# A change to a kernel

A Trainium2 kernel in raw Bass. Each change is traced through the code before it is run; then its result is given, and at the end why.

## The inputs

From the reference program:

~~~python
kernel_name = 'mk_xattn_ffn_d1_seqx_r4_f78b94'
~~~

The reference program's inputs, by name, type and shape:

~~~text
x: float32 [4, 512, 256]
ctx_1024: float32 [4, 1024, 256]
mask_BxS2_ik0: int32 [4, 1024]
L0_xattn_w_q: float32 [256, 256]
L0_xattn_w_k: float32 [256, 256]
L0_xattn_w_v: float32 [256, 256]
L0_xattn_w_o: float32 [256, 256]
L0_ffn_ln1_weight: float32 [256]
L0_ffn_ln1_bias: float32 [256]
L0_ffn_ln2_weight: float32 [256]
L0_ffn_ln2_bias: float32 [256]
L0_ffn_qkv_weight: float32 [384, 256]
L0_ffn_proj_weight: float32 [256, 256]
L0_ffn_router_weight: float32 [8, 256]
L0_ffn_moe_w1: float32 [8, 256, 512]
L0_ffn_moe_w2: float32 [8, 512, 256]
~~~

## The kernel

This version passes the check below. Parts that the changes do not touch are left out, as marked.

~~~python
import numpy as np
import concourse.bass as bass
from concourse import mybir
from contextlib import ExitStack
F32 = mybir.dt.float32
F32R = mybir.dt.float32r
BF16 = mybir.dt.bfloat16
I32 = mybir.dt.int32
ALU = mybir.AluOpType
ACT = mybir.ActivationFunctionType
AX = mybir.AxisListType
P = 128
B, SQ, SK, D = 4, 512, 1024, 256
H, DK = 16, 16
KC = D // P
QT, KT = SQ // P, SK // P
NT = B * QT
EPS = 1e-5
MASKED = -10000.0
HH = H // 2
UNITS = 2 * B
CD = D // HH
QUADS = 2 * UNITS
GROUPS = QUADS * KT
PIECE_RUNS = ((0, 3), (1, 2), (2, 1))
R_MASK = sum(n for _, n in PIECE_RUNS) * DK
R_MAX = R_MASK + 2
R_ALL = R_MAX + 3
MASK_PARTS = (-39936.0, -64.0)
assert sum(MASK_PARTS) == MASKED * DK ** 0.5
def attention_jobs():
    def proj(b):
        jobs = [("xT", b)] + [("q", b, j) for j in range(QT)] + [("trq", b)]
        for g in range(2):
            jobs += [("kv", b, g * 4 + j) for j in range(4)] + [("trk", b, g)]
        return jobs
    def maxes(quad):
        return [("max", quad, h, qt) for h in range(4) for qt in range(QT)] + [("mxt", quad)]
    cost = {"xT": 1.5, "q": .85, "kv": 1.4, "trq": 2., "trk": 2., "max": 1.13, "mxt": 2.}
    before = proj(0) + maxes(0)
    places = [[] for _ in range(GROUPS)]
    for b in range(B):
        work = maxes(4 * b + 1)
        if b + 1 < B:
            coming = proj(b + 1)[1:]
            second = maxes(4 * b + 2)
            work += second[:4] + coming[:10] + second[4:] + coming[10:] + maxes(4 * b + 3) + maxes(4 * b + 4)
        else:
            work += maxes(4 * b + 2) + maxes(4 * b + 3)
        first = max(32 * b - LEAD, 0)
        last = 32 * b + 32 - LEAD if b + 1 < B else GROUPS - 8 - LEAD
        total, spent = sum(cost[j[0]] for j in work), 0.0
        for j in work:
            places[first + int(spent / total * (last - first))].append(j)
            spent += cost[j[0]]
    for quad in range(QUADS - 1):
        places[8 * quad + 9].append(("out", quad))
    for b in range(B - 1):
        places[32 * b + 3].insert(0, ("xT", b + 1))
        places[32 * b + 33].append(("oT", b))
        places[32 * b + 34].insert(0, ("oP", b))
    after = [("out", QUADS - 1), ("oT", B - 1), ("oP", B - 1)]
    jobs = before + [j for now in places for j in now] + after
    index = {j: n for n, j in enumerate(jobs)}
    for b in range(B - 1):
        assert index[("oT", b)] < index[("oP", b)] < index.get(("xT", b + 2), len(jobs))
        assert index[("xT", b + 1)] < index[("q", b + 1, 0)] and index[("xT", b + 1)] < index[("out", 4 * b)]
    return index, before, places, after
LEAD = 4
def cross_attention(nc, ctx, io, xt, wide, narrow, values):
    index, before, places, after = attention_jobs()
    jobs = sorted(index, key=index.get)
    def sb(name, shape, dt):
        return ctx.enter_context(nc.sbuf_tensor(name, shape, dt))
    def sem(name):
        return ctx.enter_context(nc.semaphore(name))
# ... lines 77 to 81 left out
    mcol_i = sb("mcol_i", [P, B * KT], I32)
    mcol = sb("mcol", [P, B * KT], F32)
    kcos = sb("kcos", [P, 2, KT, CD], F32)
    ksin = sb("ksin", [P, 2, KT, CD], F32)
    mcoef = sb("mcoef", [2 * B, 1], F32)
    mrow = sb("mrow", [2 * B, SK], BF16)
# ... lines 88 to 99 left out
    pieces = sb("pieces", [P, 2, 3, KC, 512], BF16)
    rest = sb("rest", [P, KC, 512], F32)
# ... lines 102 to 106 left out
    NP = 7
    probs = sb("probs", [P, NP, SQ], F32)
    wraw = {w: probs[:, n, :].rearrange("p (k d) -> p k d", k=KC) for n, w in enumerate("qkvo")}
    mrow_i = probs[0:2 * B, 4:6, :].rearrange("r a n -> r (a n)").bitcast(I32)
# ... lines 111 to 116 left out
    q_dram = nc.dram_tensor("q_pieces", [B, 3, KC, P, SQ], BF16, kind="Internal").ap()
    m_dram = nc.dram_tensor("m_pieces", [QUADS, 4, 3, SQ], BF16, kind="Internal").ap()
    k_dram = nc.dram_tensor("k_pieces", [B, 3, KC, P, SK], BF16, kind="Internal").ap()
    x_in = [sem(f"x_in{b}") for b in range(B)]
    w_in, tab_in, c_in = sem("w_in"), sem("tab_in"), sem("c_in")
# ... lines 122 to 125 left out
    w_split, c_high, c_split, mask_set = sem("w_split"), sem("c_high"), sem("c_split"), sem("mask_set")
    var_set, std_set, xn_set, values_prepared = sem("var_set"), sem("std_set"), sem("xn_set"), sem("values_prepared")
    dve_step = sem("dve_step")
    pe_done, dve_done, act_done, pool_done = sem("pe_done"), sem("dve_done"), sem("act_done"), sem("pool_done")
    score_ready, exp_done, pv_done, outT_set = sem("score_ready"), sem("exp_done"), sem("pv_done"), sem("outT_set")
    STACK = 16 * (2 * len(PIECE_RUNS) + 1)
    SPLIT = ("xT", "trq", "trk", "mxt", "oT")
    ACT_KINDS = SPLIT + ("kv",)
    POOL_KINDS = ("q", "kv", "trq", "trk")
    PIECED = ("trq", "trk")
    def act_count(n):
        return sum(j[0] in ACT_KINDS for j in jobs[:n + 1])
    def pool_count(n):
        return sum(j[0] in POOL_KINDS for j in jobs[:n + 1])
    def last_before(n, kinds):
        return max((m for m in range(n) if jobs[m][0] in kinds), default=-1)
    high_context = {("trk", b, 1): 2 * b + 2 for b in range(B - 1)}
    high_context |= {("mxt", max(4 * b - 1, 0)): 2 * b + 3 for b in range(B - 1)}
    def tile_number(j):
        return j[1] * (QT + KT) + (j[2] if j[0] == "q" else QT + j[2])
    def transposed_by(tile):
        b, r = divmod(tile, QT + KT)
        return index[("trq", b) if r < QT else ("trk", b, (r - QT) // 4)]
    def piece_job(j):
        return 3 * j[1] + (0 if j[0] == "trq" else 1 + j[2])
    def pieces_stored(last, i):
        return sum(t % 2 == i for t in range(last + 1))
    block = ctx.enter_context(nc.Block())
    @block.sync
    def _(sp):
        def load_x(b):
            sp.dma_start(xt[:, QT * b:QT * b + QT, :],
                         io["x"][SQ * b:SQ * b + SQ, :].rearrange("(t p) d -> p t d", p=P)).then_inc(x_in[b], 16)
        def load_context(i):
            if i > 0:
                sp.wait_ge(c_split, i)
            sp.dma_start(craw[:, :, :], io["ctxT"][:, 512 * i:512 * i + 512].rearrange("(k p) t -> p k t", p=P)).then_inc(c_in, 16)
        def load_stack(u):
            b, c = divmod(u, 2)
            if u >= 3:
                sp.wait_ge(score_ready, 64 * (u - 2))
            row = 0
            for piece, n in PIECE_RUNS:
                rows = slice(row, row + DK * n)
                sp.dma_start(qst[u % 3][rows, :, :].rearrange("r h t -> r (h t)"),
                             q_dram[b, piece, c].rearrange("(d h) t -> d (h t)", h=HH)
                             .unsqueeze(0).to_broadcast([n, DK, HH * SQ])).then_inc(stack_in[u % 3], 16)
                sp.dma_start(kst[u % 3][rows, :, :].rearrange("r h t -> r (h t)"),
                             k_dram[b, 0:n, c].rearrange("a (d h) t -> a d (h t)", h=HH)).then_inc(stack_in[u % 3], 16)
                row += DK * n
            sp.dma_start(kst[u % 3][R_MASK:R_MAX, :, :],
                         mrow[2 * b:2 * b + 2, :].unsqueeze(1).to_broadcast([2, HH, SK])).then_inc(stack_in[u % 3], 16)
        def load_max_rows(quad):
            u, h = quad // 2, 4 * (quad % 2)
            sp.wait_ge(dve_done, index[("mxt", quad)] + 1)
            sp.dma_start(m_dram[quad], mxp[:, :, :]).then_inc(maxrow_out, 16)
            sp.wait_ge(maxrow_out, 16 * (quad + 1))
            if quad >= 2:
                sp.wait_ge(score_ready, 32 * (quad - 2) + 1)
            sp.dma_start(qst[u % 3][R_MAX:R_ALL, h:h + 4, :], m_dram[quad].rearrange("h a t -> a h t")).then_inc(maxrow_in[quad % 2], 16)
        def store_pieces(j):
            sp.wait_ge(pool_done, pool_count(index[j]))
            dst = q_dram[j[1]] if j[0] == "trq" else k_dram[j[1]][:, :, :, 512 * j[2]:512 * j[2] + 512]
            sp.dma_start(dst.rearrange("a c p t -> p (a c) t"),
                         pieces[:, piece_job(j) % 2, :, :, :].rearrange("p a c t -> p (a c) t")).then_inc(pieces_out[piece_job(j) % 2], 16)
        def stacks(b):
            store_pieces(("trq", b))
            store_pieces(("trk", b, 0))
            store_pieces(("trk", b, 1))
            for i in range(2):
                sp.wait_ge(pieces_out[i], 16 * pieces_stored(3 * b + 2, i))
            load_stack(2 * b)
            load_stack(2 * b + 1)
        load_x(0)
        load_context(0)
        for dst, name in ((ident[:, :], "ident"), (mcol_i[:, :], "mask_col"), (mrow_i, "mask_row"), (mcoef[:, :], "mask_coef")):
            sp.dma_start(dst, io[name]).then_inc(tab_in, 16)
        sp.dma_start(cos[:, :, :], io["cos"]).then_inc(tab_in, 16)
        sp.dma_start(sin[:, :, :], io["sin"]).then_inc(tab_in, 16)
        for b in range(1, B):
            load_x(b)
        load_context(1)
        load_context(2)
        sp.wait_ge(ones_in, 6 * 16)
        sp.wait_ge(mask_set, 1)
        stacks(0)
        load_max_rows(0)
        load_context(3)
        for b in range(B):
            load_max_rows(4 * b + 1)
            load_max_rows(4 * b + 2)
            if b + 1 < B:
                stacks(b + 1)
                if b + 2 < B:
                    load_context(2 * b + 4)
                load_max_rows(4 * b + 3)
                if b + 2 < B:
                    load_context(2 * b + 5)
                load_max_rows(4 * b + 4)
        load_max_rows(QUADS - 1)
    @block.gpsimd
    def _(pool):
        nc.gpsimd.memset(ones[:, :], 1.0).then_inc(ones_set, 1)
        for i in range(3):
            for st, n in ((qst[i], HH), (kst[i], 2 * HH)):
                pool.wait_ge(ones_set, 1)
                pool.dma_start(st[R_MASK:R_ALL, :, :].rearrange("r h (a n) -> r (h a) n", n=512),
                               ones[0:R_ALL - R_MASK, :].unsqueeze(1).to_broadcast([R_ALL - R_MASK, n, 512])).then_inc(ones_in, 16)
        def split_context(i):
            part = slice(512 * (i % 2), 512 * (i % 2) + 512)
            pool.wait_ge(c_high, i + 1)
            nc.gpsimd.tensor_tensor(c_lo[:, :, part], craw[:, :, :], c_hi[:, :, part].bitcast(F32), ALU.subtract).then_inc(c_split, 1)
        split_context(0)
        split_context(1)
        for i in range(2):
            nc.gpsimd.memset(vaug[i][:, :, :, DK:DK + 1], 1.0).then_inc(values_prepared, 1)
        def job(j):
            n, kind = index[j], j[0]
            if kind not in POOL_KINDS:
                if j in high_context:
                    split_context(high_context[j])
                return
            pool.wait_ge(dve_done, n + 1)
            if kind in ("q", "kv"):
                r = tile_number(j)
                nc.gpsimd.tensor_tensor(roped[:, r % 8, :], roped[:, r % 8, :], rope_b[:, r % 2, :], ALU.add).then_inc(pool_done, 1)
                return
            i = piece_job(j) % 2
            nc.gpsimd.tensor_tensor(pieces[:, i, 2, :, :], rest[:, :, :], pieces[:, i, 1, :, :], ALU.subtract).then_inc(pool_done, 1)
            if j in high_context:
                split_context(high_context[j])
        for j in jobs:
            job(j)
    @block.scalar
    def _(act):
        for w in "qkvo":
            act.dma_start(wraw[w], io["w" + w].rearrange("(k p) n -> p k n", p=P)).then_inc(w_in, 16)
        for i, tiles in enumerate((slice(0, QT), slice(QT, NT))):
            act.wait_ge(var_set, i + 1)
            nc.scalar.activation(std[:, tiles], varc[:, tiles], ACT.Sqrt).then_inc(std_set, 1)
        def job(j):
            n, kind = index[j], j[0]
            if kind not in ACT_KINDS:
                return
            act.wait_ge(pe_done, n + 1)
            src = wide[n % 2]
            if kind == "kv":
                b, kt = j[1:]
                if kt == 0:
                    if b < 2:
                        act.wait_ge(values_prepared, 3)
                    else:
                        act.wait_ge(pv_done, 32 * (b - 1))
                nc.scalar.activation(vaug[b % 2][:, kt, :, 0:DK],
                                     src[:, 1, 0:D].rearrange("p (h d) -> p h d", h=H), ACT.Copy).then_inc(act_done, 1)
                return
            if kind in ("xT", "oT"):
                m = last_before(n, ("q", "oP"))
                if m >= 0:
                    act.wait_ge(pe_done, m + 1)
                dst, src = xT_hi[:, :, :], src[:, :, :]
            elif kind in ("trq", "trk"):
                if piece_job(j) >= 2:
                    act.wait_ge(pieces_out[piece_job(j) % 2], 16 * (piece_job(j) // 2))
                dst, src = pieces[:, piece_job(j) % 2, 0, :, :], src[:, :, :]
            else:
                if j[1] > 0:
                    act.wait_ge(maxrow_out, 16 * j[1])
                dst, src = mxp[:, 0, :], src[0:4, 0, :]
            nc.scalar.activation(dst, src, ACT.Copy).then_inc(act_done, 1)
        def exponential(g, hq):
            n = 4 * g + hq
            act.wait_ge(score_ready, n + 1)
            if n >= NP:
                act.wait_ge(pv_done, (n - NP) // 4 + 1)
            nc.scalar.activation(probs[:, n % NP, :], narrow[n % 3][:, :], ACT.Exp, scale=DK ** -0.5).then_inc(exp_done, 1)
        def take_out(quad):
            act.wait_ge(pv_done, 8 * (quad + 1))
            if quad >= 1:
                act.wait_ge(pe_done, index[("out", quad - 1)] + 1)
            nc.scalar.activation(outT[:, :], values[:, :], ACT.Copy).then_inc(outT_set, 1)
        for j in before:
            job(j)
        for g in range(GROUPS):
            now = places[g]
            exponential(g, 0)
            exponential(g, 1)
            for j in now[0:1]:
                job(j)
            exponential(g, 2)
# ... lines 316 to 326 left out
    def _(dve):
        steps = [0]
        def step(ins):
            steps[0] += 1
            ins.then_inc(dve_step, 1)
        def settle():
            dve.wait_ge(dve_step, steps[0])
        nc.vector.memset(values[:, :], 0.0).then_inc(values_prepared, 1)
        def statistics(batches):
            for b in batches:
                dve.wait_ge(x_in[b], 16)
                for t in range(QT * b, QT * b + QT):
                    step(nc.vector.bn_stats(stats[:, t, :], xt[:, t, :]))
            settle()
            tiles = slice(QT * batches[0], QT * batches[-1] + QT)
            for t in range(tiles.start, tiles.stop):
                step(nc.vector.bn_aggr(mv[:, t, :], stats[:, t, :]))
            settle()
            nc.vector.tensor_scalar_add(varc[:, tiles], mv[:, tiles, 1], EPS).then_inc(var_set, 1)
        def deviations(i, tiles):
            dve.wait_ge(std_set, i + 1)
            step(nc.vector.reciprocal(rstd[:, tiles], std[:, tiles]))
            settle()
        def split_weight(w):
            step(nc.vector.tensor_copy(w_hi[w][:, :, :], wraw[w]))
            settle()
            nc.vector.tensor_tensor(w_lo[w][:, :, :], wraw[w], w_hi[w][:, :, :].bitcast(F32), ALU.subtract).then_inc(w_split, 1)
        def key_tables(b):
            for out, table in ((kcos, cos), (ksin, sin)):
                step(nc.vector.tensor_tensor(out[:, b % 2, :, :], table[:, :, :],
                                             mcol[:, KT * b:KT * b + KT].unsqueeze(2).to_broadcast([P, KT, CD]), ALU.mult))
        def normalise(b):
            for t in range(QT):
                nc.vector.tensor_scalar(xn[:, t, :], xt[:, QT * b + t, :], mv[:, QT * b + t, 0:1],
                                        rstd[:, QT * b + t:QT * b + t + 1], ALU.subtract, ALU.mult).then_inc(xn_set, 1)
        def high_part(i):
            b, g = divmod(i, 2)
            dve.wait_ge(c_in, 16 * (i + 1))
            if b > 0:
                dve.wait_ge(pe_done, index[("kv", b - 1, 4 * g + 3)] + 1)
            nc.vector.tensor_copy(c_hi[:, :, 512 * g:512 * g + 512], craw[:, :, :]).then_inc(c_high, 1)
        statistics([0])
        dve.wait_ge(w_in, 64)
        split_weight("q")
        deviations(0, slice(0, QT))
        normalise(0)
        high_part(0)
        split_weight("k")
        split_weight("v")
        statistics(list(range(1, B)))
        dve.wait_ge(tab_in, 96)
        step(nc.vector.tensor_scalar(mcol[:, :], mcol_i[:, :], 0.0, None, ALU.not_equal))
        nc.vector.tensor_scalar(mrow[:, :], mrow_i, 0.0, mcoef[:, 0:1], ALU.is_equal, ALU.mult).then_inc(mask_set, 1)
        high_part(1)
        settle()
        key_tables(0)
        split_weight("o")
        deviations(1, slice(QT, NT))
        def job(j):
            n, kind = index[j], j[0]
            slot = wide[n % 2]
            dve.wait_ge(pe_done, n + 1)
            if kind in SPLIT:
                dve.wait_ge(act_done, act_count(n))
            if kind in PIECED or kind == "mxt":
                m = last_before(n, PIECED)
                if m >= 0:
                    dve.wait_ge(pool_done, pool_count(m))
            if kind in ("xT", "oT"):
                nc.vector.tensor_tensor(xT_lo[:, :, :], slot[:, :, :], xT_hi[:, :, :].bitcast(F32), ALU.subtract).then_inc(dve_done, 1)
                if kind == "xT" and j[1] + 1 < B:
                    key_tables(j[1] + 1)
                if j == ("xT", 0):
                    normalise(1)
                elif kind == "oT" and j[1] + 2 < B:
                    normalise(j[1] + 2)
            elif kind in ("q", "kv"):
                r = tile_number(j)
                if r >= 2:
                    before_last = [m for m in range(n) if jobs[m][0] in ("q", "kv")][-2]
                    dve.wait_ge(pool_done, pool_count(before_last))
                    if r >= 8:
                        dve.wait_ge(pe_done, transposed_by(r - 8) + 1)
# ... lines 410 to 420 left out
                nc.vector.tensor_tensor(rot, swapped, s.rearrange("p (i two) -> p i two", two=2)
                                        .unsqueeze(3).to_broadcast([P, CD // 2, 2, HH]), ALU.mult).then_inc(dve_done, 1)
            elif kind in ("trq", "trk"):
                part = pieces[:, piece_job(j) % 2, :, :, :]
                step(nc.vector.tensor_tensor(rest[:, :, :], slot[:, :, :], part[:, 0, :, :], ALU.subtract))
                settle()
                nc.vector.tensor_copy(part[:, 1, :, :], rest[:, :, :]).then_inc(dve_done, 1)
            elif kind == "mxt":
                left = rest[0:4, 0, :]
# ... lines 430 to 432 left out
                settle()
                nc.vector.tensor_tensor(mxp[:, 2, :], left, mxp[:, 1, :], ALU.subtract).then_inc(dve_done, 1)
            elif kind == "max":
                quad, h, qt = j[1:]
                if quad >= 2 and h == 0 and qt == 0:
                    dve.wait_ge(pe_done, index[("mxt", quad - 2)] + 1)
                nc.vector.tensor_reduce(mx[quad % 2][:, 4 * qt + h:4 * qt + h + 1], slot[:, :, :], axis=AX.XY, op=ALU.max,
                                        negate=True).then_inc(dve_done, 1)
            elif kind == "out":
                b, first = j[1] // 4, 64 * (j[1] % 4)
                if b > 0 and first == 0:
                    dve.wait_ge(pe_done, index[("oT", b - 1)] + 1)
                if j[1] > 0:
                    dve.wait_ge(dve_done, index[("out", j[1] - 1)] + 1)
                o = slot[:, 0, :].rearrange("p (q h e) -> p q h e", q=QT, e=32)
                step(nc.vector.reciprocal(rec[:, :].rearrange("p (q h e) -> p q h e", q=QT, e=1), o[:, :, :, DK:DK + 1]))
                settle()
                nc.vector.tensor_tensor(attn[:, :, first:first + 64].rearrange("p q (h d) -> p q h d", d=DK), o[:, :, :, 0:DK],
                                        rec[:, :].rearrange("p (q h e) -> p q h e", q=QT, e=1).to_broadcast([P, QT, 4, DK]),
                                        ALU.mult).then_inc(dve_done, 1)
            elif kind == "oP":
                b = j[1]
                xb = xt[:, QT * b:QT * b + QT, :]
                nc.vector.tensor_tensor(xb, slot[:, :, :].rearrange("p k (t d) -> p (k t) d", d=D), xb, ALU.add).then_inc(dve_done, 1)
        for j in jobs:
            job(j)
            if j in high_context:
                high_part(high_context[j])
    @block.tensor
    def _(pe):
        pe.wait_ge(tab_in, 96)
        pe.wait_ge(values_prepared, 3)
        def project(out, hi, lo, t, w, cols=slice(0, D)):
            for i, (a, c) in enumerate(((hi, w_hi[w]), (hi, w_lo[w]), (lo, w_hi[w]))):
                for k in range(KC):
                    last = nc.tensor.matmul(out, a[:, k, P * t:P * t + P], c[:, k, cols],
                                            start=(i, k) == (0, 0), stop=(i, k) == (2, KC - 1))
            return last
        def job(j):
            n, kind = index[j], j[0]
            slot = wide[n % 2]
            if n >= 2:
                pe.wait_ge(dve_done, n - 1)
                if jobs[n - 2][0] == "kv":
                    pe.wait_ge(act_done, act_count(n - 2))
            if kind == "xT":
                pe.wait_ge(xn_set, QT * (j[1] + 1))
                for k in range(KC):
                    for t in range(QT):
                        last = nc.tensor.transpose(slot[:, k, P * t:P * t + P], xn[:, t, P * k:P * k + P], ident[:, :])
            elif kind == "q":
                if j[2] == 0:
                    m = index[("xT", j[1])]
                    pe.wait_ge(dve_done, m + 1)
                    pe.wait_ge(w_split, 1)
                last = project(slot[:, 0, 0:D], xT_hi, xT_lo, j[2], "q")
            elif kind == "kv":
                if j[2] == 0:
                    pe.wait_ge(c_split, j[1] + 1)
                    pe.wait_ge(w_split, 3)
                project(slot[:, 0, 0:D], c_hi, c_lo, j[2], "k")
                last = project(slot[:, 1, 0:D], c_hi, c_lo, j[2], "v")
            elif kind in ("trq", "trk"):
                b = j[1]
                first = (QT + KT) * b + (0 if kind == "trq" else QT + 4 * j[2])
                pe.wait_ge(pool_done, pool_count(last_before(n, ("q", "kv"))))
                for k in range(KC):
                    for t in range(4):
                        last = nc.tensor.transpose(slot[:, k, P * t:P * t + P], roped[:, (first + t) % 8, P * k:P * k + P], ident[:, :])
            elif kind == "max":
                quad, h, qt = j[1:]
                u, h = quad // 2, 4 * (quad % 2) + h
                if h == 0 and qt == 0:
                    pe.wait_ge(stack_in[u % 3], STACK * (u // 3 + 1))
                for k in range(2):
                    last = nc.tensor.matmul(slot[:, k, :], qst[u % 3][0:R_MAX, h, P * qt:P * qt + P],
                                            kst[u % 3][0:R_MAX, h, 512 * k:512 * k + 512], start=True, stop=True)
            elif kind == "mxt":
                pe.wait_ge(dve_done, n)
                for qt in range(QT):
                    last = nc.tensor.transpose(slot[0:4, 0, P * qt:P * qt + P], mx[j[1] % 2][:, 4 * qt:4 * qt + 4], ident[:, :])
            elif kind == "out":
                pe.wait_ge(outT_set, j[1] + 1)
                for qt in range(QT):
                    last = nc.tensor.transpose(slot[:, 0, P * qt:P * qt + P], outT[:, P * qt:P * qt + P], ident[:, :])
            elif kind == "oT":
                pe.wait_ge(dve_done, index[("out", 4 * j[1] + 3)] + 1)
                for k in range(KC):
                    for t in range(QT):
                        last = nc.tensor.transpose(slot[:, k, P * t:P * t + P], attn[:, t, P * k:P * k + P], ident[:, :])
            elif kind == "oP":
                pe.wait_ge(dve_done, index[("oT", j[1])] + 1)
                pe.wait_ge(w_split, 4)
                for t in range(QT):
                    last = project(slot[:, t // 2, D * (t % 2):D * (t % 2) + D], aT_hi, aT_lo, t, "o")
            last.then_inc(pe_done, 1)
        def score(g, hq):
            u, quad, kt = g // 16, g // 8, g % 8
            n, h = 4 * g + hq, 4 * (quad % 2) + hq
            if kt == 0 and hq == 0:
                pe.wait_ge(maxrow_in[quad % 2], 16 * (quad // 2 + 1))
            if n >= 3:
                pe.wait_ge(exp_done, n - 2)
            nc.tensor.matmul(narrow[n % 3][:, :], kst[u % 3][0:R_ALL, h, P * kt:P * kt + P],
                             qst[u % 3][0:R_ALL, h, :], start=True, stop=True).then_inc(score_ready, 1)
        def weigh(g):
            b, kt = g // 32, g % 8
            pe.wait_ge(exp_done, 4 * g + 4)
            if g % 32 == 0:
                pe.wait_ge(act_done, act_count(index[("kv", b, KT - 1)]))
            if kt == 0 and g > 0:
                pe.wait_ge(outT_set, g // 8)
            for hq in range(4):
                h = 4 * (g // 8 % 4) + hq
                last = nc.tensor.matmul(values[32 * hq:32 * hq + DK + 1, :], vaug[b % 2][:, kt, h, :], probs[:, (4 * g + hq) % NP, :],
                                        start=kt == 0, stop=kt == KT - 1)
            last.then_inc(pv_done, 1)
# ... lines 550 to 568 left out
E_, F, EH = 8, 512, 4
FC = F // P
REP = H // EH
QKV = D + 2 * EH * DK
LEAST = -3.4028234663852886e38
def expert_weights(nc, ctx, io):
    def sb(name, shape, dt):
        return ctx.enter_context(nc.sbuf_tensor(name, shape, dt))
    class Weights:
# ... lines 578 to 582 left out
        arrived = ctx.enter_context(nc.semaphore("expert_arrived"))
        split = ctx.enter_context(nc.semaphore("expert_split"))
        step = ctx.enter_context(nc.semaphore("expert_step"))
    return Weights
def load_expert(sp, nc, W, io, e):
    if e > 0:
        sp.wait_ge(W.split, e)
    sp.dma_start(W.raw1[:, :, :], io["w1"][e].rearrange("(k p) f -> p k f", p=P)).then_inc(W.arrived, 16)
    sp.dma_start(W.raw2[:, :, :], io["w2"][e].rearrange("(k p) d -> p k d", p=P)).then_inc(W.arrived, 16)
def split_expert(pool, nc, W, e):
    i = e % 2
    pool.wait_ge(W.arrived, 32 * (e + 1))
    nc.gpsimd.tensor_copy(W.w1_hi[i][:, :, :], W.raw1[:, :, :]).then_inc(W.step, 1)
    nc.gpsimd.tensor_copy(W.w2_hi[i][:, :, :], W.raw2[:, :, :]).then_inc(W.step, 1)
    pool.wait_ge(W.step, 2 * (e + 1))
    nc.gpsimd.tensor_tensor(W.w1_lo[i][:, :, :], W.raw1[:, :, :], W.w1_hi[i][:, :, :].bitcast(F32), ALU.subtract)
    nc.gpsimd.tensor_tensor(W.w2_lo[i][:, :, :], W.raw2[:, :, :], W.w2_hi[i][:, :, :].bitcast(F32), ALU.subtract).then_inc(W.split, 1)
def attention_and_router(nc, ctx, io, xt, y2_hi, y2_lo, gates, W, wide, narrow, values):
    def sb(name, shape, dt):
        return ctx.enter_context(nc.sbuf_tensor(name, shape, dt))
    def sem(name):
        return ctx.enter_context(nc.semaphore(name))
# ... lines 605 to 627 left out
    which = sb("which", [P, NT, 8], mybir.dt.uint32)
# ... lines 629 to 637 left out
    dve_step = sem("dve_step2")
    def turn_full(turn):
        return 2 * min(turn + 1, 4) + max(0, min(turn + 1 - 4, 4)) + 2 * max(0, turn + 1 - 8)
# ... lines 641 to 644 left out
    def _(sp):
        sp.dma_start(ident[:, :], io["ident"]).then_inc(const_in, 16)
        sp.dma_start(lncol[:, :, :], io["lncol"]).then_inc(const_in, 16)
        sp.dma_start(iota[:, :], io["iota"]).then_inc(const_in, 16)
        for n, (name, raw, _, _) in enumerate(weights):
            if n > 0:
                sp.wait_ge(w_split, n)
            sp.dma_start(raw, io[name].rearrange("(k p) n -> p k n", p=P)).then_inc(wraw_in, 16)
        for e in range(2):
            load_expert(sp, nc, W, io, e)
    @block.gpsimd
    def _(pool):
        for e in range(2):
            split_expert(pool, nc, W, e)
        pool.wait_ge(x2_set, 1)
        nc.gpsimd.tensor_tensor(xt[:, :, :], xt[:, :, :], h0[:, :, :], ALU.add).then_inc(residual_set, 1)
    @block.scalar
    def _(act):
        def roots(k):
            act.wait_ge(var_set, k + 1)
            nc.scalar.activation(std[:, :], varc[:, :], ACT.Sqrt).then_inc(std_set, 1)
        def apply_affine(turn):
            which_norm = 0 if turn < 4 else 1
            act.wait_ge(transposed, turn + 1)
            if turn > 0:
                act.wait_ge(parts_set, turn)
            for k in range(KC):
                nc.scalar.activation(full[:, k, :], wide[turn % 2][:, k, :], ACT.Identity,
                                     scale=lncol[:, 2 * which_norm, k:k + 1], bias=lncol[:, 2 * which_norm + 1, k:k + 1]).then_inc(full_set, 1)
        roots(0)
        roots(1)
        act.wait_ge(const_in, 48)
        for s in range(B):
            apply_affine(s)
            for t in range(QT):
                i = QT * s + t
                act.wait_ge(product_ready, i + 1)
                nc.scalar.activation(qkv[:, i, :], narrow[i % 3][:, 0:QKV], ACT.Copy).then_inc(qkv_copied, 1)
        act.wait_ge(scores_set, 1)
        nc.scalar.activation(sc[:, :, :, :], sc[:, :, :, :], ACT.Exp, scale=DK ** -0.5).then_inc(exps_set, 1)
        for s in range(B):
            act.wait_ge(transposed, 4 + s + 1)
            if s > 0:
                act.wait_ge(product_ready, NT + QT * s)
            nc.scalar.activation(yT_hi[:, :, :], wide[s % 2][:, :, :], ACT.Copy).then_inc(full_set, 1)
        roots(2)
        for s in range(B):
            apply_affine(8 + s)
        act.wait_ge(shifted, 1)
        nc.scalar.activation(logits[:, :, :], logits[:, :, :], ACT.Exp).then_inc(gate_exps, 1)
    @block.vector
    def _(dve):
        steps = [0]
        def step(ins):
            steps[0] += 1
            ins.then_inc(dve_step, 1)
        def settle():
            dve.wait_ge(dve_step, steps[0])
        def statistics(k, src):
            for t in range(NT):
                step(nc.vector.bn_stats(stats[:, t, :], src[:, t, :]))
            settle()
            for t in range(NT):
                step(nc.vector.bn_aggr(mv[:, t, :], stats[:, t, :]))
            settle()
            nc.vector.tensor_scalar_add(varc[:, :], mv[:, :, 1], EPS).then_inc(var_set, 1)
            dve.wait_ge(std_set, k + 1)
            step(nc.vector.reciprocal(rstd[:, :], std[:, :]))
            settle()
        def normalise(dst, src, t):
            return nc.vector.tensor_scalar(dst, src, mv[:, t, 0:1], rstd[:, t:t + 1], ALU.subtract, ALU.mult)
        def normalise_turn(turn):
            if turn >= 10 or turn in (2, 3):
                dve.wait_ge(transposed, turn - 1)
            for t in range(QT):
                i = QT * (turn % 4) + t
                last = normalise(norm[:, turn % 2, t, :], h0[:, i, :], i)
            last.then_inc(norm_set, 1)
        def split_turn(turn, hi, lo):
            if turn < 8 and turn % 4 > 0:
                dve.wait_ge(product_ready, NT * (turn // 4) + QT * (turn % 4))
            dve.wait_ge(full_set, turn_full(turn))
            step(nc.vector.tensor_copy(hi, full[:, :, :]))
            settle()
            nc.vector.tensor_tensor(lo, full[:, :, :], hi.bitcast(F32), ALU.subtract).then_inc(parts_set, 1)
# ... lines 730 to 746 left out
        def head_dims(i, a):
            return qkv[:, i, a:a + D].rearrange("p (g r d) -> p g r d", g=EH, r=REP)
        def shared(i, a):
            return qkv[:, i, a:a + EH * DK].rearrange("p (g r d) -> p g r d", g=EH, r=1).to_broadcast([P, EH, REP, DK])
# ... lines 751 to 765 left out
        step(nc.vector.tensor_reduce(topv, by_head, axis=AX.X, op=ALU.max))
# ... lines 767 to 769 left out
        step(nc.vector.tensor_reduce(denv, by_head, axis=AX.X, op=ALU.add))
# ... lines 771 to 807 left out
        def per_tile(a):
            return a.unsqueeze(2).to_broadcast([P, NT, E_])
# ... lines 810 to 836 left out
    def _(pe):
        pe.wait_ge(const_in, 48)
        def transposes(turn, src):
            if turn >= 2:
                pe.wait_ge(parts_set, turn - 1)
            for k in range(KC):
                for t in range(QT):
                    last = nc.tensor.transpose(wide[turn % 2][:, k, P * t:P * t + P], src(t)[:, P * k:P * k + P], ident[:, :])
            last.then_inc(transposed, 1)
        def products(out, hi, lo, t, w_hi, w_lo):
            for i, (a, c) in enumerate(((hi, w_hi), (hi, w_lo), (lo, w_hi))):
                for k in range(KC):
                    last = nc.tensor.matmul(out, a[:, k, P * t:P * t + P], c[:, k, :], start=(i, k) == (0, 0), stop=(i, k) == (2, KC - 1))
            return last
        def first_turn(s):
            pe.wait_ge(norm_set, s + 1)
            transposes(s, lambda t: norm[:, s % 2, t, :])
        first_turn(0)
        for s in range(B):
            if s + 1 < B:
                first_turn(s + 1)
            pe.wait_ge(parts_set, s + 1)
            pe.wait_ge(w_split, 1)
            for t in range(QT):
                i = QT * s + t
                if i >= 3:
                    pe.wait_ge(qkv_copied, i - 2)
                products(narrow[i % 3][:, 0:QKV], yT_hi, yT_lo, t, qkvw_hi, qkvw_lo).then_inc(product_ready, 1)
        pe.wait_ge(ao_set, 1)
        pe.wait_ge(w_split, 2)
        transposes(4, lambda t: ao[:, t, :])
        for s in range(B):
            if s + 1 < B:
                transposes(4 + s + 1, lambda t: ao[:, QT * (s + 1) + t, :])
            pe.wait_ge(parts_set, 4 + s + 1)
            for t in range(QT):
                i = QT * s + t
                if i >= 3:
                    pe.wait_ge(added, i - 2)
                products(narrow[(NT + i) % 3][:, 0:D], yT_hi, yT_lo, t, projw_hi, projw_lo).then_inc(product_ready, 1)
        def last_turn(s):
            pe.wait_ge(norm_set, 4 + s + 1)
            transposes(8 + s, lambda t: norm[:, s % 2, t, :])
        last_turn(0)
        pe.wait_ge(w_split, 3)
        for s in range(B):
            if s + 1 < B:
                last_turn(s + 1)
            pe.wait_ge(parts_set, 8 + s + 1)
            for t in range(QT):
                i = QT * s + t
                last = products(values[:, E_ * i:E_ * i + E_], y2_hi, y2_lo, i, rw_hi, rw_lo)
        last.then_inc(logits_ready, 1)
def experts(nc, ctx, io, xt, y2_hi, y2_lo, gates, W, wide, narrow, values, out):
    def sb(name, shape, dt):
        return ctx.enter_context(nc.sbuf_tensor(name, shape, dt))
    def sem(name):
        return ctx.enter_context(nc.semaphore(name))
    CH = 512
    NCH = NT * P // CH
    TC = CH // P
# ... lines 898 to 907 left out
    def _(sp):
        for e in range(2, E_):
            load_expert(sp, nc, W, io, e)
        for c in range(NCH):
            sp.wait_ge(summed, TC * (chunks - NCH + c + 1))
            sp.dma_start(out[CH * c:CH * c + CH, :].rearrange("(t p) d -> p t d", p=P), xt[:, TC * c:TC * c + TC, :]).then_inc(stored, 16)
        sp.wait_ge(stored, 16 * NCH)
    @block.gpsimd
    def _(pool):
        for e in range(2, E_):
            pool.wait_ge(down_ready, TC * NCH * (e - 1))
            split_expert(pool, nc, W, e)
    @block.scalar
    def _(act):
        for m in range(chunks):
            for f in range(FC):
                act.wait_ge(up_ready, FC * m + f + 1)
                if m >= 2:
                    act.wait_ge(parts_set, FC * (m - 2) + f + 1)
                nc.scalar.activation(hid[m % 2][:, f, :], up_banks[f], ACT.Gelu_apprx_tanh).then_inc(gelu_done, 1)
    @block.vector
    def _(dve):
        def split(m):
            i = m % 2
            if m >= 2:
                dve.wait_ge(down_ready, TC * (m - 1))
            for f in range(FC):
                dve.wait_ge(gelu_done, FC * m + f + 1)
                nc.vector.tensor_copy(hid_hi[i][:, f, :], hid[i][:, f, :]).then_inc(hi_set, 1)
            for f in range(FC):
                dve.wait_ge(hi_set, FC * m + f + 1)
                nc.vector.tensor_tensor(hid_lo[i][:, f, :], hid[i][:, f, :], hid_hi[i][:, f, :].bitcast(F32), ALU.subtract).then_inc(parts_set, 1)
        split(0)
        for m in range(chunks):
            if m + 1 < chunks:
                split(m + 1)
            e, c = divmod(m, NCH)
            for j in range(TC):
                t = TC * c + j
                dve.wait_ge(down_ready, TC * m + j + 1)
                if e > 0:
                    dve.wait_ge(summed, TC * (m - NCH) + j + 1)
                nc.vector.scalar_tensor_tensor(out=xt[:, t, :], in0=down_banks[j][:, 0:D], scalar=gates[:, t, e:e + 1],
                                               in1=xt[:, t, :], op0=ALU.mult, op1=ALU.add).then_inc(summed, 1)
    @block.tensor
    def _(pe):
        def up(m):
            e, c = divmod(m, NCH)
            if c == 0:
                pe.wait_ge(W.split, e + 1)
            cols = slice(CH * c, CH * c + CH)
            for f in range(FC):
                rows = slice(P * f, P * f + P)
                if m >= 1:
                    pe.wait_ge(gelu_done, FC * (m - 1) + f + 1)
                for i, (w, y) in enumerate(((W.w1_hi, y2_hi), (W.w1_hi, y2_lo), (W.w1_lo, y2_hi))):
                    for k in range(KC):
                        last = nc.tensor.matmul(up_banks[f], w[e % 2][:, k, rows], y[:, k, cols], start=(i, k) == (0, 0), stop=(i, k) == (2, KC - 1))
                last.then_inc(up_ready, 1)
        def down(m):
            e, i = m // NCH, m % 2
            pe.wait_ge(parts_set, FC * (m + 1))
            for j in range(TC):
                toks = slice(P * j, P * j + P)
                if m >= 1:
                    pe.wait_ge(summed, TC * (m - 1) + j + 1)
                n = 0
                for h, w in ((hid_hi, W.w2_hi), (hid_hi, W.w2_lo), (hid_lo, W.w2_hi)):
                    for f in range(FC):
                        last = nc.tensor.matmul(down_banks[j][:, 0:D], h[i][:, f, toks], w[e % 2][:, f, :], start=n == 0, stop=n == 3 * FC - 1)
                        n += 1
                last.then_inc(down_ready, 1)
        up(0)
        for m in range(chunks):
            if m + 1 < chunks:
                up(m + 1)
            down(m)
def tables():
    inv = 1.0 / np.float32(10000.0) ** (np.arange(0, DK, 2, dtype=np.float32) / DK)
    ang = np.repeat(np.arange(SK, dtype=np.float32)[:, None] * inv.astype(np.float32)[None, :], 2, axis=-1)
    sign = np.where(np.arange(DK) % 2 == 0, -1.0, 1.0).astype(np.float32)
    c, s = (np.tile(v, (1, CD // DK)).reshape(KT, P, CD).transpose(1, 0, 2) for v in (np.cos(ang), np.sin(ang) * sign))
    return {"cos": np.ascontiguousarray(c), "sin": np.ascontiguousarray(s), "ident": np.eye(P, dtype=np.float32),
            "iota": np.tile(np.arange(E_, dtype=np.float32), (P, 1)),
            "mask_coef": np.tile(np.array(MASK_PARTS, np.float32), B)[:, None]}
def program(nc, io, out):
    with ExitStack() as ctx:
        xt = ctx.enter_context(nc.sbuf_tensor("xt", [P, NT, D], F32))
        wide = [ctx.enter_context(nc.psum_tensor(f"wide{i}", [P, 2, 512], F32)) for i in range(2)]
        narrow = [ctx.enter_context(nc.psum_tensor(f"narrow{i}", [P, 512], F32)) for i in range(3)]
        values = ctx.enter_context(nc.psum_tensor("values", [P, 512], F32))
        with ExitStack() as part:
            cross_attention(nc, part, io, xt, wide, narrow, values)
        y2_hi = ctx.enter_context(nc.sbuf_tensor("y2_hi", [P, KC, NT * P], F32R))
        y2_lo = ctx.enter_context(nc.sbuf_tensor("y2_lo", [P, KC, NT * P], F32R))
        gates = ctx.enter_context(nc.sbuf_tensor("gates", [P, NT, E_], F32))
        W = expert_weights(nc, ctx, io)
# ... lines 1005 to 1008 left out
def kernel(**inputs):
# ... lines 1010 to 1012 left out
    T = np.ascontiguousarray
# ... lines 1014 to 1030 left out
    io = {n: nc.dram_tensor("in_" + n, v.shape, mybir.dt.from_np(v.dtype), kind="ExternalInput").ap() for n, v in arrays.items()}
    out = nc.dram_tensor("out", (B * SQ, D), F32, kind="ExternalOutput").ap()
# ... lines 1033 to 1036 left out
~~~

## The check

Each version is built for the chip and then run in the instruction-level simulator with its race detector on. The run must end, and the outputs must be finite and agree with the reference within bounds. A version can fail by a data race, a semaphore race, a deadlock, NaN or inf, wrong values, a read of memory that it has not written, or a refusal by the build. The simulator fills memory that was never written with NaN and refuses most reads of bytes that still belong to an earlier tile.

## Change 1, to the kernel above

~~~diff
--- before.py
+++ after.py
@@ -36,17 +36,23 @@
         return jobs
     def maxes(quad):
         return [("max", quad, h, qt) for h in range(4) for qt in range(QT)] + [("mxt", quad)]
+    def interleave(many, few):
+        out, n = [], 0
+        for i, j in enumerate(many):
+            out.append(j)
+            while n < len(few) and (n + 1) * len(many) <= (i + 1) * len(few):
+                out.append(few[n])
+                n += 1
+        return out + few[n:]
     cost = {"xT": 1.5, "q": .85, "kv": 1.4, "trq": 2., "trk": 2., "max": 1.13, "mxt": 2.}
-    before = proj(0) + maxes(0)
+    before = proj(0) + proj(1)[:EARLY] + maxes(0)
     places = [[] for _ in range(GROUPS)]
     for b in range(B):
-        work = maxes(4 * b + 1)
-        if b + 1 < B:
-            coming = proj(b + 1)[1:]
-            second = maxes(4 * b + 2)
-            work += second[:4] + coming[:10] + second[4:] + coming[10:] + maxes(4 * b + 3) + maxes(4 * b + 4)
-        else:
-            work += maxes(4 * b + 2) + maxes(4 * b + 3)
+        work = sum((maxes(4 * b + i) for i in range(1, 5 if b + 1 < B else 4)), [])
+        if b == 0:
+            work = work[:17] + interleave(work[17:34], proj(1)[EARLY:]) + work[34:]
+        elif b + 1 < B:
+            work = work[:23] + interleave(work[23:40], proj(b + 1)[1:]) + work[40:]
         first = max(32 * b - LEAD, 0)
         last = 32 * b + 32 - LEAD if b + 1 < B else GROUPS - 8 - LEAD
         total, spent = sum(cost[j[0]] for j in work), 0.0
@@ -54,18 +60,21 @@
             places[first + int(spent / total * (last - first))].append(j)
             spent += cost[j[0]]
     for quad in range(QUADS - 1):
-        places[8 * quad + 9].append(("out", quad))
+        places[8 * quad + 9].insert(1, ("out", quad))
     for b in range(B - 1):
-        places[32 * b + 3].insert(0, ("xT", b + 1))
-        places[32 * b + 33].append(("oT", b))
-        places[32 * b + 34].insert(0, ("oP", b))
+        if b > 0:
+            places[32 * b + 4].insert(1, ("xT", b + 1))
+        places[32 * b + 34].insert(1, ("oT", b))
+        places[32 * b + 35].insert(1, ("oP", b))
     after = [("out", QUADS - 1), ("oT", B - 1), ("oP", B - 1)]
     jobs = before + [j for now in places for j in now] + after
     index = {j: n for n, j in enumerate(jobs)}
     for b in range(B - 1):
         assert index[("oT", b)] < index[("oP", b)] < index.get(("xT", b + 2), len(jobs))
-        assert index[("xT", b + 1)] < index[("q", b + 1, 0)] and index[("xT", b + 1)] < index[("out", 4 * b)]
+        assert index.get(("oP", b - 1), -1) < index[("xT", b + 1)] < index[("q", b + 1, 0)]
+        assert index[("xT", b + 1)] < index[("out", 4 * b)]
     return index, before, places, after
+EARLY = 11
 LEAD = 4
 def cross_attention(nc, ctx, io, xt, wide, narrow, values):
     index, before, places, after = attention_jobs()
@@ -139,8 +148,9 @@
         return sum(j[0] in POOL_KINDS for j in jobs[:n + 1])
     def last_before(n, kinds):
         return max((m for m in range(n) if jobs[m][0] in kinds), default=-1)
-    high_context = {("trk", b, 1): 2 * b + 2 for b in range(B - 1)}
-    high_context |= {("mxt", max(4 * b - 1, 0)): 2 * b + 3 for b in range(B - 1)}
+    high_context = {("kv", 0, 0): 1, ("trk", 0, 0): 2, ("trk", 0, 1): 3, ("mxt", 1): 4, ("mxt", 2): 5, ("trk", 2, 1): 6, ("mxt", 8): 7}
+    assert sorted(high_context, key=index.get) == list(high_context) and len(high_context) == 2 * B - 1
+    assert all(index[j] < index[("kv", i // 2, 4 * (i % 2))] for j, i in high_context.items())
     def tile_number(j):
         return j[1] * (QT + KT) + (j[2] if j[0] == "q" else QT + j[2])
     def transposed_by(tile):
@@ -188,14 +198,9 @@
             dst = q_dram[j[1]] if j[0] == "trq" else k_dram[j[1]][:, :, :, 512 * j[2]:512 * j[2] + 512]
             sp.dma_start(dst.rearrange("a c p t -> p (a c) t"),
                          pieces[:, piece_job(j) % 2, :, :, :].rearrange("p a c t -> p (a c) t")).then_inc(pieces_out[piece_job(j) % 2], 16)
-        def stacks(b):
-            store_pieces(("trq", b))
-            store_pieces(("trk", b, 0))
-            store_pieces(("trk", b, 1))
+        def batch_stored(b):
             for i in range(2):
                 sp.wait_ge(pieces_out[i], 16 * pieces_stored(3 * b + 2, i))
-            load_stack(2 * b)
-            load_stack(2 * b + 1)
         load_x(0)
         load_context(0)
         for dst, name in ((ident[:, :], "ident"), (mcol_i[:, :], "mask_col"), (mrow_i, "mask_row"), (mcoef[:, :], "mask_coef")):
@@ -208,19 +213,38 @@
         load_context(2)
         sp.wait_ge(ones_in, 6 * 16)
         sp.wait_ge(mask_set, 1)
-        stacks(0)
+        store_pieces(("trq", 0))
+        store_pieces(("trk", 0, 0))
+        load_context(3)
+        store_pieces(("trk", 0, 1))
+        batch_stored(0)
+        load_stack(0)
+        load_stack(1)
+        store_pieces(("trq", 1))
+        store_pieces(("trk", 1, 0))
+        load_context(4)
         load_max_rows(0)
-        load_context(3)
         for b in range(B):
             load_max_rows(4 * b + 1)
+            if b == 0:
+                load_context(5)
             load_max_rows(4 * b + 2)
+            if b == 0:
+                store_pieces(("trk", 1, 1))
+                load_context(6)
+                batch_stored(1)
+                load_stack(2)
+            elif b + 1 < B:
+                store_pieces(("trq", b + 1))
+                store_pieces(("trk", b + 1, 0))
+                store_pieces(("trk", b + 1, 1))
+                batch_stored(b + 1)
+                load_stack(2 * b + 2)
+                if b == 1:
+                    load_context(7)
+            load_max_rows(4 * b + 3)
             if b + 1 < B:
-                stacks(b + 1)
-                if b + 2 < B:
-                    load_context(2 * b + 4)
-                load_max_rows(4 * b + 3)
-                if b + 2 < B:
-                    load_context(2 * b + 5)
+                load_stack(2 * b + 3)
                 load_max_rows(4 * b + 4)
         load_max_rows(QUADS - 1)
     @block.gpsimd
@@ -235,10 +259,9 @@
             part = slice(512 * (i % 2), 512 * (i % 2) + 512)
             pool.wait_ge(c_high, i + 1)
             nc.gpsimd.tensor_tensor(c_lo[:, :, part], craw[:, :, :], c_hi[:, :, part].bitcast(F32), ALU.subtract).then_inc(c_split, 1)
-        split_context(0)
-        split_context(1)
         for i in range(2):
             nc.gpsimd.memset(vaug[i][:, :, :, DK:DK + 1], 1.0).then_inc(values_prepared, 1)
+        split_context(0)
         def job(j):
             n, kind = index[j], j[0]
             if kind not in POOL_KINDS:
@@ -249,9 +272,9 @@
             if kind in ("q", "kv"):
                 r = tile_number(j)
                 nc.gpsimd.tensor_tensor(roped[:, r % 8, :], roped[:, r % 8, :], rope_b[:, r % 2, :], ALU.add).then_inc(pool_done, 1)
-                return
-            i = piece_job(j) % 2
-            nc.gpsimd.tensor_tensor(pieces[:, i, 2, :, :], rest[:, :, :], pieces[:, i, 1, :, :], ALU.subtract).then_inc(pool_done, 1)
+            else:
+                i = piece_job(j) % 2
+                nc.gpsimd.tensor_tensor(pieces[:, i, 2, :, :], rest[:, :, :], pieces[:, i, 1, :, :], ALU.subtract).then_inc(pool_done, 1)
             if j in high_context:
                 split_context(high_context[j])
         for j in jobs:
@@ -260,9 +283,10 @@
     def _(act):
         for w in "qkvo":
             act.dma_start(wraw[w], io["w" + w].rearrange("(k p) n -> p k n", p=P)).then_inc(w_in, 16)
-        for i, tiles in enumerate((slice(0, QT), slice(QT, NT))):
+        def deviation(i, tiles):
             act.wait_ge(var_set, i + 1)
             nc.scalar.activation(std[:, tiles], varc[:, tiles], ACT.Sqrt).then_inc(std_set, 1)
+        deviation(0, slice(0, QT))
         def job(j):
             n, kind = index[j], j[0]
             if kind not in ACT_KINDS:
@@ -306,6 +330,8 @@
             nc.scalar.activation(outT[:, :], values[:, :], ACT.Copy).then_inc(outT_set, 1)
         for j in before:
             job(j)
+            if j == ("kv", 0, 4):
+                deviation(1, slice(QT, NT))
         for g in range(GROUPS):
             now = places[g]
             exponential(g, 0)
@@ -365,23 +391,18 @@
             if b > 0:
                 dve.wait_ge(pe_done, index[("kv", b - 1, 4 * g + 3)] + 1)
             nc.vector.tensor_copy(c_hi[:, :, 512 * g:512 * g + 512], craw[:, :, :]).then_inc(c_high, 1)
+        def masks():
+            dve.wait_ge(tab_in, 96)
+            step(nc.vector.tensor_scalar(mcol[:, :], mcol_i[:, :], 0.0, None, ALU.not_equal))
+            nc.vector.tensor_scalar(mrow[:, :], mrow_i, 0.0, mcoef[:, 0:1], ALU.is_equal, ALU.mult).then_inc(mask_set, 1)
+            settle()
+            key_tables(0)
         statistics([0])
         dve.wait_ge(w_in, 64)
         split_weight("q")
         deviations(0, slice(0, QT))
         normalise(0)
         high_part(0)
-        split_weight("k")
-        split_weight("v")
-        statistics(list(range(1, B)))
-        dve.wait_ge(tab_in, 96)
-        step(nc.vector.tensor_scalar(mcol[:, :], mcol_i[:, :], 0.0, None, ALU.not_equal))
-        nc.vector.tensor_scalar(mrow[:, :], mrow_i, 0.0, mcoef[:, 0:1], ALU.is_equal, ALU.mult).then_inc(mask_set, 1)
-        high_part(1)
-        settle()
-        key_tables(0)
-        split_weight("o")
-        deviations(1, slice(QT, NT))
         def job(j):
             n, kind = index[j], j[0]
             slot = wide[n % 2]
@@ -394,11 +415,9 @@
                     dve.wait_ge(pool_done, pool_count(m))
             if kind in ("xT", "oT"):
                 nc.vector.tensor_tensor(xT_lo[:, :, :], slot[:, :, :], xT_hi[:, :, :].bitcast(F32), ALU.subtract).then_inc(dve_done, 1)
-                if kind == "xT" and j[1] + 1 < B:
+                if kind == "xT" and 0 < j[1] < B - 1:
                     key_tables(j[1] + 1)
-                if j == ("xT", 0):
-                    normalise(1)
-                elif kind == "oT" and j[1] + 2 < B:
+                if kind == "oT" and j[1] + 2 < B:
                     normalise(j[1] + 2)
             elif kind in ("q", "kv"):
                 r = tile_number(j)
@@ -456,6 +475,20 @@
                 nc.vector.tensor_tensor(xb, slot[:, :, :].rearrange("p k (t d) -> p (k t) d", d=D), xb, ALU.add).then_inc(dve_done, 1)
         for j in jobs:
             job(j)
+            if j == ("xT", 0):
+                split_weight("k")
+            elif j == ("q", 0, 1):
+                split_weight("v")
+            elif j == ("q", 0, 3):
+                masks()
+            elif j == ("kv", 0, 2):
+                statistics(list(range(1, B)))
+            elif j == ("kv", 0, 5):
+                deviations(1, slice(QT, NT))
+                normalise(1)
+                key_tables(1)
+            elif j == ("kv", 1, 1):
+                split_weight("o")
             if j in high_context:
                 high_part(high_context[j])
     @block.tensor
~~~

### Trace

1. Hunks in order.
- `attention_jobs`: `before` gains `proj(1)[:11]`. `interleave` spreads the later projections, and the places of `out`, `oT`, `oP` and `xT` move.
- `high_context`: seven explicit anchors for contexts 1 to 7 (`craw`, `c_hi`, `c_lo`; `c_in`, `c_high`, `c_split`).
- SP: `stacks` is unrolled. `store_pieces`, `load_context`, `load_stack` and `load_max_rows` get a new order (`pieces_out`, `stack_in`, `maxrow_out`, `maxrow_in`).
- Pool: `vaug` memsets go before `split_context(0)`, `split_context(1)` moves to a job, and `q`/`kv` no longer return early.
- ACT: `deviation(1)` runs after `("kv",0,4)`.
- DVE: the `k`, `v` and `o` weight splits, masks and statistics move from the prologue to between jobs; `normalise(1)` and `key_tables(1)` move from the job `("xT",0)` to after `("kv",0,5)`.

2. Do the placement asserts hold? `proj` has 16 jobs, and its first 11 end with `("trk",1,0)`. `oT0`, `oP0` and `xT2` sit at 34, 35 and 36. For b=1 the total cost is 100.92. 29.12 is spent before `("q",2,0)`, so its place is 28 + int(9.23) = 37, after 36. For b=2 it is 69, after 68. `out(4)` is at 41 and `out(8)` at 73, both after their `xT`. The asserts hold.

3. `high_context` order: is it sorted, and early enough? `interleave(maxes(2), five jobs)` emits kv4 after item 3, kv5 after 6, kv6 after 10, kv7 after 13, and `("trk",1,1)` after `mxt2`. The sequence kv00, trk00, trk01, mxt1, mxt2, trk21, mxt8 is increasing, with length 7 = 2B-1. `high_part(5)` waits for PE on `("kv",1,7)`, which precedes `mxt2`. No cycle there.

4. PE waits only `c_split >= b+1` at kt 0. Does anything cover context 1 for `("kv",0,4)`? Pool runs `split_context(1)` after its `("kv",0,0)` and before `("kv",0,1)`. PE's `("trk",0,0)` waits `pool_count` through `("kv",0,3)` and precedes `("kv",0,4)`. Pool completion of the later job follows the split on the engine queue. Contexts 2 and 3 are covered by `trk(0,1)` and `trq(1)`, 4 by `trk(1,1)`, 5 by `trq(2)`, 6 by `trq(3)`, and 7 by `trq(3)`, all before their readers.

5. Context loads against SP order. `load_context(1)` waits `c_split` 1, from the prologue. `load_context(2)` waits 2, after `kv(0,0)`; nothing before that job needs later SP work. `load_context(3)` waits 3 (trk00), 4 waits 4 (trk01), 5 waits 5 (mxt1), 6 waits 6 (mxt2), 7 waits 7 (trk21). The matching `high_part(i)` waits `c_in` 16(i+1), whose load is always issued earlier: load 5 precedes `load_max_rows(2)`, and load 7 precedes `load_max_rows(7)`, ahead of `mxt8`. No deadlock.

6. Moved DVE and ACT work. DVE `statistics(1..3)` after `kv(0,2)` raises `var_set` to 2. ACT meets it after `kv(0,4)` and raises `std_set` to 2. DVE `deviations(1)` after `kv(0,5)` reads it. `normalise(1)` gives `xn_set` 8 before `("xT",1)`, and its overwrite of `xn` follows `pe_done` of `xT0`. `split_weight("k")` and `("v")` are done by the time PE's `w_split >= 3` at `kv(0,0)` passes. `wraw` "o" lives in `probs` slot 3. The read after `kv(1,1)` precedes `maxes(0)`, whose PE jobs wait `dve_done`, so exponentials come later. `key_tables(0)` ends unsettled, but `trq(0)` calls `settle()` before `kv(0,0)`; after `key_tables(1)`, `trk(0,1)` does. Lines 410 to 420 are left out and are not needed.

7. Piece slots. ACT `("trk",2,1)` is piece job 8 and waits `pieces_out[0] >= 64`, so it needs the store of `trq(2)`. SP issues that after `load_max_rows(6)`, which needs `mxt6` (ahead of `trk21`) and `score_ready >= 129` (group 32; `trk21` is at place 48). It closes.

8. Stack loads. `load_stack(3)` waits `score_ready` 64, `load_stack(4)` 128, `load_stack(5)` 192. Max jobs of quad 4 need stack 2, loaded after `load_max_rows(2)`; quad 6 needs stack 3, loaded before `load_max_rows(4)`. Fine.

9. Max rows, last trip. In the old loop, `load_max_rows(4 * b + 3)` stood under `if b + 1 < B`, so quads 3, 7 and 11 came from the loop and 15 from the tail `load_max_rows(QUADS - 1)`. Now the line stands outside the `if`. b=3 calls 13, 14, 15, and the unchanged tail calls 15 again. Is the second call harmless?

10. First call for 15: it waits for `mxt15`, stores `mxp` to `m_dram[15]`, waits `maxrow_out >= 256`, waits `score_ready >= 417`, then starts a DMA from `m_dram[15]` to `qst[1][R_MAX:R_ALL, 4:8, :]` (u=7, 7 % 3 = 1) that increments `maxrow_in[1]`. SP does not wait for that DMA.

11. Second call: `dve_done` is already met, so `sp.dma_start(m_dram[quad], mxp[:, :, :])` is issued at once. It writes `m_dram[15]` while the first call's read may be in flight. The Trainium skill's DMA page says two DMAs on one queue are not ordered and only the completion semaphore orders them. Next, `maxrow_out >= 256` is already true (16 stores gave 256, this one makes 272), so the third access reads `m_dram[15]` with its own store unfinished. It also writes `qst[1]` rows `R_MAX:R_ALL` with nothing ordering it against the earlier `qst` load.

12. PE side: `score` for quad 15 waits `maxrow_in[1] >= 128`, eight loads, then reads `qst[1][0:R_ALL, h, :]` for groups 120 to 127. The duplicate load makes the count 144, and no PE wait covers it. Its write is therefore unordered with those matmul reads. Shares of both loads' increments may also make up 128, a semaphore race on the same root. The bytes are identical, so values might agree, yet the accesses still conflict.

13. Weighing: build, placement, context and stack waits all close. The duplicated quad 15 call leaves unordered DRAM and SBUF accesses on every schedule. The first met is the second store to `m_dram[15]` against the prior read, followed by the read behind a stale wait and the `qst[1]` write against PE. The semaphore race is second in rank. The forecast is a data race reported near the end of the attention part.

Verdict before the run: it fails with a data race (chance of passing: 4 in 100).

### Result

The version failed with a data race.

~~~text
RaceCondition: Single-core race (core 0)
WRITE(rest) without proper synchronization with prior op READ(rest) which is DVE instruction #185, but this WRITE is only synchronized with DVE instructions through #184.
Prior Instruction I-2532 : DVE TensorTensor wait:S[dve_step]>=57 out=[dt.bfloat16@mxp_set+1024:[[1536, 4], [1, 512]]] in=[dt.float32@rest_set:[[1024, 4], [1, 512]], dt.bfloat16@mxp_set+512:[[1536, 4], [1, 512]]] op=AluOpType.subtract  update:S[dve_done]++1
Current Instruction I-2539 : DVE TensorTensor wait:S[pool_done]>=25 out=[dt.float32@rest_set:[[1024, 128], [1, 1024]]] in=[dt.float32@wide1_set:[[1024, 128], [1, 1024]], dt.bfloat16@pieces_set+3072:[[6144, 128], [1, 1024]]] op=AluOpType.subtract  update:S[dve_step]++1
~~~

## Trying a fix

The new `before.py` order puts `("trk",1,1)` directly after `("mxt",2)`: `interleave` emits the fifth of five jobs after the seventeenth item. I-2532 is `mxt2`'s last subtract, DVE #185, which reads `left` in `rest` and raises `dve_done`. I-2539 is `trk`'s first write of `rest`; its `pool_done>=25` is batch 0's 15 plus ten through `("trk",1,0)`. PE at job n waits only `dve_done >= n - 1`, so job n-1 is not covered. The repair needs a DVE wait on `dve_done >= n` before that write; placed in `job`, it keeps the new order and serves any such adjacency. Later batches put other jobs between. Steps 9 to 12 also hold: quad 15 is loaded twice, so the tail call goes.

~~~diff
--- before.py
+++ after.py
@@ -247,5 +247,4 @@
                 load_stack(2 * b + 3)
                 load_max_rows(4 * b + 4)
-        load_max_rows(QUADS - 1)
     @block.gpsimd
     def _(pool):
@@ -414,4 +413,6 @@
                 if m >= 0:
                     dve.wait_ge(pool_done, pool_count(m))
+                if kind in PIECED and jobs[n - 1][0] == "mxt":
+                    dve.wait_ge(dve_done, n)
             if kind in ("xT", "oT"):
                 nc.vector.tensor_tensor(xT_lo[:, :, :], slot[:, :, :], xT_hi[:, :, :].bitcast(F32), ALU.subtract).then_inc(dve_done, 1)
~~~

The wait counts every earlier DVE job, including `mxt2`, so its read of `rest` ends before `trk` writes. All counted increments stand earlier in DVE order, so no deadlock or uncounted increment follows. The loop still loads quads 1 to 15 once each, and `maxrow_in[1]` ends at 128, the value PE waits for. The remaining risk is a later fault resting on the left-out loop lines around the moved `out` jobs; the printed waits otherwise close. Chance of passing: 83 in 100.

The patched version passed the check.

The run confirms that the wait and the removed tail call together pass; neither hunk ran alone, and the patched version was not run on a chip. The wait cures the reported fault. The cause's "waits only" is false: PE also waits `pool_done` through `("kv",1,7)`, which precedes `("mxt",2)`. A PE wait on `dve_done` n in `trk` would serve too.

## Why change 1 failed

Under this check, a DVE write needs an observed completion of an earlier DVE read of the same bytes; this rule comes from the message. The last `settle()` before the write stands in `mxt` ahead of #185, and #185 raises `dve_done`, so no wait that DVE had passed covered it. Before the change, `second[4:] + coming[10:]` put kv jobs after the `mxt`, and waits through Pool and PE carried the order. The Trainium skill's page "VectorE: DVE Perf Modes" reports stale data in a same-engine read-after-write with no semaphore; here the order is a write after a read, and neither version was run on a chip, so harm on a chip is unclear.

The trace in hindsight. The data race came by a wrong cause: `rest` was never traced. Step 3 recorded "`("trk",1,1)` after `mxt2`", the deciding adjacency, but examined only context anchors. Step 13 is false: "The first met is the second store to `m_dram[15]`"; the race reported first is on `rest`.

Steps 9 to 12 name a second fault that the code supports: quad 15 is loaded in the loop and again at the tail. The first run stopped before it could report that. The patched version drops the tail call, so no run showed the duplicate by itself.

To carry over. When jobs that share a scratch buffer are reordered, recheck each pair of conflicting accesses whose surroundings changed (two PE matmuls of one row tile apart): find a wait or an explicit drain, direct or through other engines or later operations, that covers the completion of the earlier access before the later one starts, even on one engine such as DVE.
